# Layer norms, ridge-inverse low-rank attention with decaying state, and sign-weight FFN

A Trainium2 kernel in raw Bass, and a series of changes to it. Each change is traced through the code, then its result is given.

The kernel runs 32 chunks of 128 rows through layer norms, Gram matrices, block inverses with a ridge, a decayed state, the output projection with its residual, and a feed-forward part with sign weights. `plan` builds one list, `ORDER`, and the sync, gpsimd, scalar, vector and tensor engines each walk it, issuing whatever part of a step is theirs. Matmul results live in eight PSUM banks, handed over by the `filled` and `drained` semaphores whose counts `plan` records in `WHERE` and `BEFORE`. Some SBUF buffers are single (`x2`, `ysc`, `ht`), and others rotate over two or three slots (`hsplit`, `yo`, `x2b`). Explicit semaphore waits order every reuse, on the same engine as well as between engines.

## The inputs

The reference program's inputs, by name, type and shape:

~~~text
L0_attn_x: float32 [4, 1024, 256]
L0_attn_ln_g: float32 [256]
L0_attn_ln_b: float32 [256]
L0_attn_Wq: float32 [256, 1024]
L0_attn_Wk: float32 [256, 1024]
L0_attn_Wv: float32 [256, 1024]
L0_attn_Wo: float32 [1024, 256]
L0_ffn_w1: float32 [1024, 256]
L0_ffn_b1: float32 [1024]
L0_ffn_w2: float32 [256, 1024]
L0_ffn_b2: float32 [256]
~~~

## The kernel

This version passes the check below. Parts that the changes do not touch are left out, as marked.

~~~python
from contextlib import ExitStack
import concourse.bass as bass
from concourse import mybir
P = 128
ALU = mybir.AluOpType
ACT = mybir.ActivationFunctionType
AX = mybir.AxisListType
F32 = mybir.dt.float32
F16 = mybir.dt.float16
BATCH, SEQ, DM = 4, 1024, 256
HEADS, HD, RANK = 16, 64, 8
CHUNK = P
CPB = SEQ // CHUNK
NCH = BATCH * CPB
PAIRS = HEADS // 2
QUADS = 4
KT = DM // P
HALF = HD // 2
FF = 1024
FT = FF // P
BANK = 512
NBANKS = 8
RIDGE, LN_EPS, SCALE, DECAY = 1e-4, 1e-5, 0.125, 0.9
GROUPS = (1, 3) + (4,) * 7
FIRST = tuple(sum(GROUPS[:g]) for g in range(len(GROUPS)))
TURNS = tuple(range(NCH))
BANKS = dict(T=1, K=2, V=2, Q=2, G=2, FT=2, FB=1, SP=1, SX=1, SV=1, S=1, U=2, W=2, Y=2, YT=1, Z=2,
             NZ=1, WRA=2, WRB=2, OT=2, WO=1, Y3=1, HID=2, OUT=1)
PE_WEIGHT = dict(T=.25, K=3.45, V=3.45, Q=3.6, G=1.8, FT=.9, FB=.4, SP=.6, SX=.7, SV=.9, S=.5, U=.5, W=1.1, Y=.4, YT=.4,
                 Z=.4, NZ=.4, WRA=.4, WRB=.4, OT=1., WO=3.5, Y3=.3, HID=1.9, OUT=1.9)
ACT_WEIGHT = dict(T=.9, K=1.2, V=1.2, Q=1.2, G=1.2, FT=1.2, FB=.5, SP=.5, SX=1.8, SV=.6, S=.3, U=1.3, W=1.2, Y=.5, YT=.3,
                  Z=.6, NZ=.4, OT=1.2, Y3=.7, GE0=2.5, GE1=2.5)
DVE_WEIGHT = dict(WRA=.5, WRB=.5, WO=1.9, X3=1.3, LO0=.75, LO1=.75, OUT=.95)
SIDE_EVERY = 1.7
FFN_PIECES = 11
def pivot_weight(t):
    return .6 + .0021 * HALF * (HALF - 1 - t)
def plan():
    order, where, before = [], {}, {}
    held = [None] * NBANKS
    taken = [0] * NBANKS
    free = [0.0] * NBANKS
    now = dict(pe=22.0, act=22.0, dve=100.0)
    open_at = dict()
    staged, sweep_order, pivots = [], [], {}
    waiting = [(0, b) for b in range(BATCH)]
    small_at, spread_at, small_done = {}, {}, {}
    gram_at, schur_at, solve_at = {}, {}, {}
    def advance_dve():
        while True:
            for b, t in list(small_at.items()):
                if t <= now["pe"]:
                    del small_at[b]
                    order.append(("SML", b))
                    order.append(("MSTORE", b))
                    now["dve"] = max(now["dve"], t) + 8.0
                    spread_at[b] = now["dve"] + 3.0
            for b, t in list(spread_at.items()):
                if t <= now["pe"]:
                    del spread_at[b]
                    order.append(("MI", b))
                    small_done[b] = now["pe"] + 4.0
            ripe = [s for s in waiting if (gram_at, open_at)[s[0]].get(s[1], 1e9) <= now["pe"]]
            if ripe and len(staged) < 2:
                s = max(ripe, key=lambda s: (s[0], -s[1]))
                waiting.remove(s)
                sweep_order.append(s)
                j = len(sweep_order) - 1
                order.append(("SLOAD", j))
# ... lines 70 to 117 left out
    SCHUR = ("SP", "SX", "SV")
# ... lines 119 to 134 left out
    SOLVE = ("S", "U", "W", "Y", "YT", "Z")
    solve = dict(next=0, loaded=0)
    under_way = []
    def load_solve(c):
        if c < NCH and c == solve["loaded"] and solve_at.get(c // CPB, 1e9) <= now["pe"]:
            put("LS", c)
            solve["loaded"] += 1
# ... lines 142 to 164 left out
    def side():
        return schur_slot() or solve_slot()
    main = [0.0]
    def host(step, c):
        put(step, c)
        main[0] += PE_WEIGHT.get(step, 0.0)
        if main[0] >= SIDE_EVERY:
            main[0] = 0.0
            side()
# ... lines 174 to 183 left out
    def wait_for_batch(b):
        while b not in small_done or small_done[b] > now["pe"]:
            if not side():
                now["pe"] += 1.0
            advance_dve()
    turns = len(TURNS)
    factors = set()
    def load_factors(r):
        if 0 <= r < turns and r not in factors and ("Z", TURNS[r]) in where:
            put("LF", r)
            factors.add(r)
    for r in range(-2, turns + 3):
        def on(n):
            return 0 <= n < turns
# ... lines 198 to 231 left out
ORDER, SWEEPS, WHERE, BEFORE = plan()
def build(nc, x, ln_g, ln_b, Wq, Wk, Wv, Wo, w1, b1, w2, b2, out):
    x_chunks = x.rearrange("b s d -> (b s) d").rearrange("(c p) d -> p c d", p=P)
    out_chunks = out.rearrange("b s d -> (b s) d").rearrange("(c p) d -> c p d", p=P)
    def scratch(name, shape):
        return nc.dram_tensor(name, shape, F32, kind="Internal").ap()
# ... lines 238 to 245 left out
    with ExitStack() as ctx:
        def sb(name, shape, dt=F32):
            return ctx.enter_context(nc.sbuf_tensor(name, shape, dt))
        def sem(name):
            return ctx.enter_context(nc.semaphore(name))
        psum = ctx.enter_context(nc.psum_tensor("psum", [P, NBANKS * BANK], F32))
# ... lines 252 to 362 left out
        block = ctx.enter_context(nc.Block())
        def wait(eng, s, value):
            if value > 0:
                eng.wait_ge(s, value)
        def is_filled(step, c):
            k, n = WHERE[step, c]
            return filled[k], n + 1
        def is_drained(step, c):
            k, n = WHERE[step, c]
            return drained[k], n + 1
        def place(step, c):
            k = WHERE[step, c][0]
            return psum[:, BANK * k:BANK * (k + BANKS[step])]
        def fill(step, c):
            return filled[WHERE[step, c][0]]
        def drain(step, c):
            return drained[WHERE[step, c][0]]
        def pieces(t, width):
            return t.rearrange("p (h n) -> p h n", n=width)
        def rows(q):
            return slice(HALF * q, HALF * (q + 1))
        def side(a):
            return slice(HD * a, HD * (a + 1))
        def zm(t):
            return t[:, 0:4 * (HD + RANK)].rearrange("p (k n) -> p k n", n=HD + RANK)
        def y2t(t):
            return t[:, 4 * (HD + RANK):].rearrange("p (k n) -> p k n", n=HD)
        J = {s: j for j, s in enumerate(SWEEPS)}
        SWEEP_DMAS = (1, 4)
        PIV = 3
        PER_SWEEP = 1 + PIV * (HALF - 1) + 1
        @block.sync
        def _(sp):
# ... lines 396 to 409 left out
            sp.dma_start(b1c[:], b1.rearrange("(t p) -> p t", p=P), allow_slow_non_contiguous=True).then_inc(b1_loaded, 16)
            sp.dma_start(b2r[:], b2.rearrange("(a d) -> a d", a=1).broadcast_to([P, DM])).then_inc(b2_loaded, 16)
            def load_schur(c):
                b, n = c // CPB, c % 4
# ... lines 414 to 448 left out
            def load_factors(r):
                c = TURNS[r]
                wait(sp, f_stored[c % 2], 16 * (c // 2 + 1))
                if r >= 3:
                    sp.wait_ge(*is_filled("WRB", r - 3))
                sp.dma_start(fl[:, r % 3], f_d[c]).then_inc(fac_loaded[r % 3], 16)
            def load_residual(r):
                if r == 0:
                    for m in range(2):
                        sp.wait_ge(res_stored[m], 16 * len(GROUPS[m::2]))
                if r >= 2:
                    sp.wait_ge(*is_drained("WO", r - 2))
                sp.dma_start(resl[:, r % 2], res_d[TURNS[r]]).then_inc(res_loaded[r % 2], 16)
            for step, c in ORDER:
                if step == "G":
                    sp.wait_ge(*is_drained("G", c))
                    sp.dma_start(gc_d[c].rearrange("h r n -> r h n"), gc[:, c % 2]).then_inc(gc_stored[c % 2], 16)
                elif step == "LC":
                    load_schur(c)
                elif step == "SX":
                    sp.wait_ge(*is_drained("SX", c))
                    sp.dma_start(r_d[c], pt[:, c % 2]).then_inc(r_stored[c % 2], 16)
                elif step == "SV":
                    sp.wait_ge(*is_drained("SV", c))
                    sp.dma_start(sv_d[c], sv[:, c % 2]).then_inc(sv_stored[c % 2], 16)
                elif step == "LS":
                    load_solve(c)
                elif step == "Z":
                    sp.wait_ge(*is_drained("Z", c))
                    sp.dma_start(f_d[c], fac[:, c % 2]).then_inc(f_stored[c % 2], 16)
                elif step == "LF":
# ... lines 480 to 487 left out
                elif step == "OUT":
                    sp.wait_ge(o_done, c + 1)
                    sp.dma_start(out_chunks[TURNS[c]], yo[:, c % 2]).then_inc(out_stored[c % 2], 16)
            for n in range(2):
                sp.wait_ge(out_stored[n], 16 * NCH // 2)
        @block.gpsimd
        def _(pool):
            def load_x(g):
                pool.dma_start(xg[:, g % 2, 0:GROUPS[g]], x_chunks[:, FIRST[g]:FIRST[g] + GROUPS[g]]
                               ).then_inc(x_loaded[g % 2], 16)
            load_x(0)
            load_x(1)
            nc.gpsimd.memset(half_neg[:], -0.5).then_inc(consts_ready, 1)
            nc.gpsimd.memset(ident[:], 0.0).then_inc(eye_ready, 1)
            pool.wait_ge(eye_ready, 1)
            nc.gpsimd.affine_select(out=ident[:], in_=ident[:], compare_op=ALU.not_equal, fill=1.0, base=0,
                                    pattern=[[-1, P]], channel_multiplier=1).then_inc(eye_ready, 1)
            pool.wait_ge(consts_ready, 1)
            for g, size in enumerate(GROUPS):
                pool.wait_ge(veps_ready, 2 * g + 1)
                nc.gpsimd.tensor_tensor(rstd[:, 0:size], veps[:, 0:size], half_neg[:, 0:size], ALU.pow).then_inc(rstd_ready, 1)
                pool.wait_ge(veps_ready, 2 * g + 2)
                nc.gpsimd.tensor_tensor(rstd2[:, 0:size], veps2[:, 0:size], half_neg[:, 0:size], ALU.pow
                                        ).then_inc(rstd_ready, 1)
                pool.wait_ge(res_ready, g + 1)
                if g + 2 < len(GROUPS):
                    load_x(g + 2)
                pool.dma_start(res_d[FIRST[g]:FIRST[g] + size].rearrange("k p d -> p k d"), lng[:, g % 2, 0:size]
                               ).then_inc(res_stored[g % 2], 16)
                if g == 2:
                    nc.gpsimd.memset(ones[:], 1.0).then_inc(consts_ready, 1)
                if g == 3:
                    nc.gpsimd.memset(rr[:], 0.0).then_inc(cleared, 1)
                if g == 4:
                    nc.gpsimd.memset(lt[:], 0.0).then_inc(cleared, 1)
            def load_sweep(j):
                which, b = SWEEPS[j]
                if j >= 2:
                    pool.wait_ge(sweep_stored[j - 2], 16)
                else:
                    for n in range(2):
                        pool.wait_ge(res_stored[n], 16 * len(GROUPS[n::2]))
                buf = work[:, j % 2]
                nc.gpsimd.memset(buf[:, :, HALF:HD], 0.0).then_inc(work_cleared, 1)
                pool.wait_ge(work_cleared, 2 * j + 1)
                eye = sweep_mem[:, HALF * HD * (j % 2) + HALF:HALF * HD * (j % 2 + 1):HD + 1]
                nc.gpsimd.memset(eye, 1.0).then_inc(work_cleared, 1)
                if which == 0:
                    for n in range(2):
                        pool.wait_ge(gc_stored[n], 16 * CPB // 2 * (b + 1))
                    src = gc_d[CPB * b:CPB * (b + 1), :, :, 0:HALF].rearrange("c h (s r) n -> (c h s) r n", s=2)[:, 0:HALF]
                    pool.dma_start(buf[:, :, 0:HALF], src).then_inc(sweep_loaded[j], 16)
                else:
                    for n in range(2):
                        pool.wait_ge(sv_stored[n], 16 * CPB // 2 * (b + 1))
                    for s in range(PAIRS // 2):
                        src = sv_d[CPB * b:CPB * (b + 1), :, s, 0:HALF].rearrange("c (q i) n -> (c q) i n", q=QUADS)
                        pool.dma_start(buf[rows(s), :, 0:HALF], src).then_inc(sweep_loaded[j], 16)
            def store_sweep(j):
                which, b = SWEEPS[j]
                pool.wait_ge(inverted, j + 1)
                pool.dma_start((lead_d, comp_d)[which][b], work[:, j % 2]).then_inc(sweep_stored[j], 16)
            def load_small(b):
                if b:
                    pool.wait_ge(m_inverted, b)
                nc.gpsimd.memset(msw[:, :, RANK:], 0.0).then_inc(m_cleared, 1)
                pool.wait_ge(m_cleared, 2 * b + 1)
                flat = msw[:].rearrange("p i n -> p (i n)")
                nc.gpsimd.memset(flat[:, RANK::2 * RANK + 1], 1.0).then_inc(m_cleared, 1)
                for n in range(2):
                    pool.wait_ge(f_stored[n], 16 * CPB // 2 * (b + 1))
                src = f_d[CPB * b:CPB * (b + 1)].rearrange("c (q r) n -> (c q) r n", q=QUADS)
                for k in range(4):
                    cols = slice((HD + RANK) * k + HD, (HD + RANK) * (k + 1))
                    pool.dma_start(msw[rows(k), :, 0:RANK], src[:, 0:RANK, cols]).then_inc(m_loaded, 16)
            def store_small(b):
                pool.wait_ge(m_inverted, b + 1)
                pool.dma_start(minv_d[b], minv[:]).then_inc(minv_stored, 16)
            for step, c in ORDER:
                if step == "SLOAD":
                    load_sweep(c)
                elif step == "SSTORE":
                    store_sweep(c)
                elif step == "MLOAD":
                    load_small(c)
                elif step == "MSTORE":
                    store_small(c)
                elif step == "WO":
                    pool.wait_ge(ve3_ready, c + 1)
                    nc.gpsimd.tensor_tensor(rs3[:], ve3[:], half_neg[:, 0:1], ALU.pow).then_inc(rs3_ready, 1)
        @block.scalar
        def _(act):
            def place_eyes():
                act.wait_ge(eye_ready, 2)
                act.wait_ge(cleared, 2)
                for a in range(2):
                    sl = rows(2 * a + 1)
                    eye = ident[sl, sl].unsqueeze(1).broadcast_to([HALF, 2 * PAIRS, HALF])
                    nc.scalar.copy(rr[sl, :, :, HALF:].rearrange("p a h n -> p (a h) n"), eye).then_inc(eyes_placed, 1)
                    nc.scalar.copy(lt[sl].rearrange("p a h n -> p (a h) n"), eye).then_inc(eyes_placed, 1)
            def weights(n):
                if n == 0:
                    act.wait_ge(ffw_loaded, 32)
                if n < 4:
                    for t in range(2 * n, 2 * n + 2):
                        wait(act, abs_done, t)
                        nc.scalar.activation(absw[:, 0:DM], w1n[:, t], ACT.Abs, accum_out=alpha1[:, t:t + 1]).then_inc(abs_done, 1)
                elif n < 6:
                    t = n - 4
                    act.wait_ge(abs_done, FT + t)
                    nc.scalar.activation(absw, w2n[:, t], ACT.Abs, accum_out=alpha2[:, t:t + 1]
                                         ).then_inc(abs_done, 1)
                elif n < 10:
                    act.wait_ge(abs_done, FT + KT)
                    t = n - 6
                    part = w1n[:, 4 * t:4 * t + 4] if t < 2 else w2n[:, t - 2]
                    nc.scalar.activation(part, part, ACT.Sign).then_inc(sign_done, 1)
                else:
                    nc.scalar.mul(alpha1[:], alpha1[:], 1.0 / DM).then_inc(alpha_done, 1)
                    nc.scalar.mul(alpha2[:], alpha2[:], 1.0 / FF).then_inc(alpha_done, 1)
                    act.wait_ge(alpha_done, 2)
                    for t in range(KT):
                        nc.scalar.activation(diag[:, t], ident[:], ACT.Copy, scale=alpha2[:, t:t + 1]).then_inc(diag_done, 1)
                    nc.scalar.copy(ident16[:], ident[:]).then_inc(eye16_done, 1)
            def normalized(c):
                if c == 0:
                    act.wait_ge(consts_loaded, 32)
                act.wait_ge(*is_filled("T", c))
                for t in range(KT):
                    ins = nc.scalar.activation(xnt[:, c, t], place("T", c)[:, P * t:P * (t + 1)], ACT.Identity,
                                               scale=gain[:, t:t + 1], bias=bias[:, t:t + 1])
                ins.then_inc(drain("T", c), 1)
            def projected(step, c, n):
                act.wait_ge(*is_filled(step, c))
                if c:
                    act.wait_ge(*is_filled("G", c - 1))
                nc.scalar.copy(kv[:, n], place(step, c)).then_inc(drain(step, c), 1)
            def queries(r):
                act.wait_ge(*is_filled("Q", r))
                if r >= 2:
                    act.wait_ge(*is_filled("OT", r - 2))
                nc.scalar.copy(ql[:, r % 2].rearrange("p h r -> p (h r)"), place("Q", r)).then_inc(drain("Q", r), 1)
            def gram(c):
                act.wait_ge(*is_filled("G", c))
                wait(act, gc_stored[c % 2], 16 * (c // 2))
                nc.scalar.copy(gc[:, c % 2].rearrange("p h n -> p (h n)"), place("G", c)).then_inc(drain("G", c), 1)
            def signs(n):
                act.wait_ge(*is_filled("FT", n))
                if n < 2:
                    dst = s1t[:, n]
                else:
                    dst = s2t[:, 4 * (n - 2):4 * (n - 1)].rearrange("p t d -> p (t d)")
                nc.scalar.copy(dst, place("FT", n)).then_inc(drain("FT", n), 1)
            def leading_inverse(c):
                act.wait_ge(*is_filled("SP", c))
                wait(act, r_stored[c % 2], 16 * (c // 2))
                nc.scalar.copy(pt[:, c % 2].rearrange("p h n -> p (h n)"), place("SP", c)[:, 0:PAIRS * HALF]
                               ).then_inc(drain("SP", c), 1)
            def crosses(c):
                act.wait_ge(*is_filled("SX", c))
                if c >= 2:
                    act.wait_ge(*is_filled("SV", c - 2))
                src = place("SX", c)[:, 0:PAIRS * HALF]
                for a in range(2):
                    nc.scalar.mul(lt[rows(2 * a), c % 2].rearrange("p h n -> p (h n)"), src[rows(2 * a)], -1.0)
                for a in range(2):
                    ins = nc.scalar.mul(pt[rows(2 * a + 1), c % 2].rearrange("p h n -> p (h n)"), src[rows(2 * a + 1)], -1.0)
                ins.then_inc(drain("SX", c), 1)
            def complements(c):
                act.wait_ge(*is_filled("SV", c))
                wait(act, sv_stored[c % 2], 16 * (c // 2))
                nc.scalar.copy(sv[:, c % 2].rearrange("p s n -> p (s n)"), place("SV", c)[:, 0:12 * HALF]
                               ).then_inc(drain("SV", c), 1)
            def comp_inverse(c):
                act.wait_ge(*is_filled("S", c))
                if c >= 2:
                    act.wait_ge(*is_filled("U", c - 2))
                nc.scalar.copy(st[:, c % 2].rearrange("p s n -> p (s n)"), place("S", c)[:, 0:4 * HALF]
                               ).then_inc(drain("S", c), 1)
            def lower_rows(c):
                act.wait_ge(*is_filled("U", c))
                if c >= 2:
                    act.wait_ge(*is_filled("W", c - 2))
                src = place("U", c).rearrange("p (u n) -> p u n", u=2)[:, :, 0:4 * HD].rearrange("p u (s n) -> p u s n", n=HD)
                for a in range(2):
                    sl = rows(2 * a + 1)
                    ins = nc.scalar.copy(cu[sl, c % 2].rearrange("p (s u) n -> p u s n", u=2), src[sl])
                ins.then_inc(drain("U", c), 1)
            def solved(c):
                act.wait_ge(*is_filled("W", c))
                if c >= 2:
                    act.wait_ge(*is_filled("Z", c - 2))
                nc.scalar.copy(ww[:, c % 2, :, 0:HD], pieces(place("W", c), HD)).then_inc(drain("W", c), 1)
            def basis_rows(c):
                act.wait_ge(*is_filled("Y", c))
                wait(act, f_stored[c % 2], 16 * (c // 2))
                src = place("Y", c).rearrange("p (b n) -> p b n", b=2)[:, :, 0:2 * HD].rearrange("p b (n e) -> p n b e", e=HD)
                nc.scalar.copy(y2t(fac[:, c % 2]).rearrange("p (n b) e -> p n b e", b=2), src).then_inc(drain("Y", c), 1)
            def basis(c):
                act.wait_ge(*is_filled("YT", c))
                src = place("YT", c)[:, 0:2 * P].rearrange("p (n q r) -> p n q r", n=2, q=QUADS)[:, :, :, 0:RANK]
                dst = ww[:, c % 2].rearrange("p (n w q) k -> p n w q k", n=2, w=2)[:, :, 0, :, HD:]
                nc.scalar.copy(dst, src).then_inc(drain("YT", c), 1)
            def factors(c):
                act.wait_ge(*is_filled("Z", c))
                src = place("Z", c).rearrange("p (b n) -> p b n", b=2)[:, :, 0:2 * (HD + RANK)].rearrange(
                    "p b (n e) -> p n b e", e=HD + RANK)
                nc.scalar.copy(zm(fac[:, c % 2]).rearrange("p (n b) e -> p n b e", b=2), src).then_inc(drain("Z", c), 1)
            def applied(r):
                act.wait_ge(*is_filled("NZ", r))
                if r >= 2:
                    act.wait_ge(*is_filled("WRB", r - 2))
                nc.scalar.copy(nz[:, r % 2].rearrange("p k n -> p (k n)"), place("NZ", r)[:, 0:4 * HD]
                               ).then_inc(drain("NZ", r), 1)
            def attended(r):
                act.wait_ge(*is_filled("OT", r))
                if r >= 2:
                    act.wait_ge(*is_filled("WO", r - 2))
                else:
                    act.wait_ge(*is_filled("G", NCH - 1))
                nc.scalar.mul(ot[:, r % 2], place("OT", r), SCALE).then_inc(drain("OT", r), 1)
            def turned(r):
                act.wait_ge(*is_filled("Y3", r))
                if r:
                    act.wait_ge(*is_filled("HID", r - 1))
                nc.scalar.copy(y3t[:].rearrange("p a t r -> p (a t r)"), place("Y3", r)).then_inc(drain("Y3", r), 1)
            def gelu(r, n):
# ... lines 715 to 718 left out
                if n == 0:
                    act.wait_ge(*is_filled("HID", r))
                wait(act, low_done, 2 * (r - 1) + n + 1)
                for t in range(4 * n, 4 * n + 4):
                    nc.scalar.activation(ht[:, P * t:P * (t + 1)], place("HID", r)[:, P * t:P * (t + 1)], ACT.Gelu,
                                         scale=alpha1[:, t:t + 1], bias=b1c[:, t:t + 1]).then_inc(gelu_done, 1)
                if r >= 2:
                    act.wait_ge(*is_filled("OUT", r - 2))
                act.wait_ge(gelu_done, FT * r + 4 * n + 4)
                nc.scalar.copy(hsplit[:, r % 2, 0, 4 * n:4 * n + 4].rearrange("p t r -> p (t r)"),
                               ht[:, BANK * n:BANK * (n + 1)]).then_inc(drain("HID", r) if n else high_done, 1)
            for step, c in ORDER:
                if step == "T":
# ... lines 732 to 777 left out
        def _(dve):
            V = nc.vector
            dve.wait_ge(consts_ready, 1)
            step_of = [0]
            def link(ins):
                step_of[0] += 1
                ins.then_inc(ln_step, 1)
            def settle():
                dve.wait_ge(ln_step, step_of[0])
            def statistics(src, size, moments, var_eps):
                for k in range(size):
                    link(V.bn_stats(stats[:, k], src[:, k]))
                settle()
                for k in range(size):
                    link(V.bn_aggr(moments[:, k], stats[:, k]))
                settle()
                V.tensor_scalar(var_eps[:, 0:size], moments[:, 0:size, 1], LN_EPS, None, ALU.add).then_inc(veps_ready, 1)
            for g, size in enumerate(GROUPS):
                n = g % 2
# ... lines 797 to 806 left out
                for k in range(size):
                    V.tensor_scalar(xhat[:, FIRST[g] + k], lng[:, n, k], mv2[:, k, 0:1], rstd2[:, k:k + 1],
                                    ALU.subtract, ALU.mult).then_inc(hat_done, 1)
                dve.wait_ge(hat_done, FIRST[g] + size)
                V.tensor_tensor(lng[:, n, 0:size], lng[:, n, 0:size], xg[:, n, 0:size], ALU.add).then_inc(res_ready, 1)
            def pivot(j, t):
                a = work[:, j % 2]
                base = PER_SWEEP * j
                if t == 0:
# ... lines 816 to 818 left out
                    dg = sweep_mem[:, HALF * HD * (j % 2):HALF * HD * (j % 2 + 1):HD + 1]
                    V.tensor_scalar(dg, dg, RIDGE, None, ALU.add).then_inc(swept, 1)
                done = base + 1 + PIV * t
                dve.wait_ge(swept, done)
                V.reciprocal(rd[:, t:t + 1], a[:, t, t:t + 1]).then_inc(swept, 1)
                if t < HALF - 1:
# ... lines 825 to 832 left out
                    rest = a[:, t + 1:HALF, t + 1:t + 1 + HALF]
                    V.tensor_tensor(rest, rest, tile, ALU.subtract).then_inc(swept, 1)
                else:
                    dve.wait_ge(swept, done + 1)
                    V.tensor_tensor(a[:, :, 0:HALF], a[:, :, HALF:HD], rd[:].unsqueeze(2).broadcast_to([P, HALF, HALF]),
                                    ALU.mult).then_inc(inverted, 1)
            def small(b):
# ... lines 840 to 842 left out
                for t in range(RANK - 1):
                    done = base + PIV * t
                    m = RANK - 1 - t
                    tile = mouter[:, 0:m * RANK].rearrange("p (i n) -> p i n", i=m)
                    wait(dve, m_step, done)
                    V.reciprocal(mrd[:, t:t + 1], msw[:, t, t:t + 1]).then_inc(m_step, 1)
                    dve.wait_ge(m_step, done + 1)
# ... lines 850 to 853 left out
                    dve.wait_ge(m_step, done + 2)
                    rest = msw[:, t + 1:RANK, t + 1:t + 1 + RANK]
                    V.tensor_tensor(rest, rest, tile, ALU.subtract).then_inc(m_step, 1)
                done = base + PIV * (RANK - 1)
                dve.wait_ge(m_step, done)
                V.reciprocal(mrd[:, RANK - 1:RANK], msw[:, RANK - 1, RANK - 1:RANK]).then_inc(m_step, 1)
                dve.wait_ge(m_step, done + 1)
                low = msw[:, :, RANK:]
                V.tensor_tensor(msw[:, :, 0:RANK], low, mrd[:].unsqueeze(2).broadcast_to([P, RANK, RANK]), ALU.mult
                                ).then_inc(m_step, 1)
                dve.wait_ge(m_step, done + 2)
                turned = [msw[:, :, RANK * n:RANK * (n + 1)].rearrange("p t i -> p i t") for n in range(2)]
                V.tensor_tensor(mprod[:], turned[1].unsqueeze(2).broadcast_to([P, RANK, RANK, RANK]),
                                turned[0].unsqueeze(1).broadcast_to([P, RANK, RANK, RANK]), ALU.mult).then_inc(m_step, 1)
                dve.wait_ge(m_step, done + 3)
                if b:
                    dve.wait_ge(minv_stored, 16 * b)
                V.tensor_reduce(minv[:], mprod[:], AX.X, ALU.add).then_inc(m_inverted, 1)
            def decay(r, h):
                step = ("WRA", "WRB")[h]
                dve.wait_ge(*is_filled(step, r))
                src = place(step, r).rearrange("p (q n) -> p q n", q=2)[:, :, 0:2 * HD]
                new, old = (state[:, n % 2, BANK // 2 * h:BANK // 2 * (h + 1)].rearrange("p (q n) -> p q n", q=2)
                            for n in (r, r - 1))
                if r >= 2:
                    dve.wait_ge(*is_filled("OT", r - 2))
                if TURNS[r] % CPB == 0:
                    V.tensor_copy(new, src).then_inc(drain(step, r), 1)
                else:
                    dve.wait_ge(*is_drained(step, r - 1))
                    V.scalar_tensor_tensor(out=new, in0=old, scalar=DECAY, in1=src, op0=ALU.mult, op1=ALU.add
                                           ).then_inc(drain(step, r), 1)
            def attention_out(r):
                if r == 0:
                    for m in range(2):
                        dve.wait_ge(gc_stored[m], 16 * NCH // 2)
                    dve.wait_ge(b2_loaded, 16)
                    dve.wait_ge(*is_drained("FB", 0))
                dve.wait_ge(*is_filled("WO", r))
                dve.wait_ge(res_loaded[r % 2], 16 * (r // 2 + 1))
                V.tensor_tensor(x2, place("WO", r)[:, 0:DM], resl[:, r % 2], ALU.add).then_inc(drain("WO", r), 1)
                dve.wait_ge(*is_drained("WO", r))
                V.bn_stats(st3[:], x2).then_inc(ln3_step, 1)
                dve.wait_ge(ln3_step, 4 * r + 1)
                V.bn_aggr(mv3[:], st3[:]).then_inc(ln3_step, 1)
                dve.wait_ge(ln3_step, 4 * r + 2)
                V.tensor_scalar(ve3[:], mv3[:, 1:2], LN_EPS, None, ALU.add).then_inc(ve3_ready, 1)
                V.tensor_tensor(x2b[:, r % 3], x2, b2r[:], ALU.add).then_inc(x2b_done, 1)
            def third_norm(r):
                dve.wait_ge(rs3_ready, r + 1)
                V.tensor_scalar(x3, x2, mv3[:, 0:1], rs3[:], ALU.subtract, ALU.mult).then_inc(ln3_step, 1)
                if r:
                    dve.wait_ge(*is_filled("Y3", r - 1))
                V.tensor_scalar(x3split[:, 0], x2, mv3[:, 0:1], rs3[:], ALU.subtract, ALU.mult).then_inc(ln3_step, 1)
                dve.wait_ge(ln3_step, 4 * r + 4)
                V.tensor_tensor(x3split[:, 1], x3, x3split[:, 0], ALU.subtract).then_inc(x3_ready, 1)
            def low(r, n):
                if n == 0:
                    dve.wait_ge(high_done, r + 1)
                else:
                    dve.wait_ge(*is_drained("HID", r))
                t = slice(4 * n, 4 * n + 4)
                V.tensor_tensor(hsplit[:, r % 2, 1, t].rearrange("p t r -> p (t r)"), ht[:, BANK * n:BANK * (n + 1)],
                                hsplit[:, r % 2, 0, t].rearrange("p t r -> p (t r)"), ALU.subtract).then_inc(low_done, 1)
            def finish(r):
                dve.wait_ge(*is_filled("OUT", r))
                V.tensor_tensor(ysc, place("OUT", r)[:, 0:DM], alpha2r[:], ALU.mult).then_inc(drain("OUT", r), 1)
                dve.wait_ge(*is_drained("OUT", r))
                dve.wait_ge(x2b_done, r + 1)
                wait(dve, out_stored[r % 2], 16 * (r // 2))
                V.tensor_tensor(yo[:, r % 2], ysc, x2b[:, r % 3], ALU.add).then_inc(o_done, 1)
            for step, c in ORDER:
                if step == "PIV":
                    pivot(*c)
                elif step == "SML":
                    small(c)
                elif step == "WRA":
                    decay(c, 0)
                elif step == "WRB":
                    decay(c, 1)
                elif step == "WO":
                    attention_out(c)
                elif step == "X3":
                    third_norm(c)
                elif step == "LO0":
                    low(c, 0)
                elif step == "LO1":
                    low(c, 1)
                elif step == "OUT":
                    finish(c)
        @block.tensor
        def _(pe):
            mm = nc.tensor.matmul
            def begin(step, c):
                for held, e in BEFORE[step, c]:
                    pe.wait_ge(*is_drained(held, e))
                return place(step, c)
            def transpose_input(c):
                if c == 0:
                    pe.wait_ge(eye_ready, 2)
                dst = begin("T", c)
                pe.wait_ge(hat_done, c + 1)
                for t in range(KT):
                    ins = nc.tensor.transpose(dst[:, P * t:P * (t + 1)], xhat[:, c, P * t:P * (t + 1)], ident[:])
                ins.then_inc(fill("T", c), 1)
            def project(step, c, n):
                if c == 0:
                    pe.wait_ge(qkv_loaded[n], 16)
                dst = begin(step, c)
                pe.wait_ge(*is_drained("T", c))
                for half in range(2):
                    cols = slice(BANK * half, BANK * (half + 1))
                    for t in range(KT):
                        ins = mm(dst[:, cols], xnt[:, c, t], wqkv[:, n, t, cols], start=t == 0, stop=t == KT - 1)
                ins.then_inc(fill(step, c), 1)
            def queries(r):
                if r == 0:
                    pe.wait_ge(qkv_loaded[2], 16)
                dst = begin("Q", r)
                for h in range(PAIRS):
                    cols = slice(P * h, P * (h + 1))
                    for t in range(KT):
                        ins = mm(dst[:, cols], wqkv[:, 2, t, cols], xnt[:, TURNS[r], t], start=t == 0, stop=t == KT - 1)
                ins.then_inc(fill("Q", r), 1)
            def gram(c):
                dst = begin("G", c)
                pe.wait_ge(*is_drained("K", c))
                pe.wait_ge(*is_drained("V", c))
                for h in range(PAIRS):
                    for a in range(2):
                        cols = side(2 * h + a)
                        ins = mm(dst[side(a), P * h:P * (h + 1)], kv[:, 0, cols], kv[:, :, cols], start=True, stop=True)
                ins.then_inc(fill("G", c), 1)
# ... lines 987 to 997 left out
            def spread_alpha():
                dst = begin("FB", 0)
                pe.wait_ge(diag_done, 2)
                pe.wait_ge(consts_ready, 2)
                mm(dst[:, 0:DM], ones[:], diag[:].rearrange("p t d -> p (t d)"), start=True, stop=True
                   ).then_inc(fill("FB", 0), 1)
            def leading_inverse(c):
                dst = begin("SP", c)
                pe.wait_ge(schur_loaded[c % 4], 48 * (c // 4 + 1))
                for h in range(PAIRS):
                    for a in range(2):
                        sl = rows(2 * a)
                        ins = mm(dst[sl, HALF * h:HALF * (h + 1)], lp[sl, c % 2, h, HALF:], lp[sl, c % 2, h, 0:HALF],
                                 start=True, stop=True)
                ins.then_inc(fill("SP", c), 1)
            def crosses(c):
                dst = begin("SX", c)
                pe.wait_ge(*is_drained("SP", c))
                for h in range(PAIRS):
                    at = slice(HALF * h, HALF * (h + 1))
# ... lines 1018 to 1024 left out
            def complements(c):
                if c == 0:
                    pe.wait_ge(eyes_placed, 4)
                dst = begin("SV", c)
                pe.wait_ge(*is_drained("SX", c))
                for h in range(PAIRS):
                    at = slice(3 * HALF * (h // 2), 3 * HALF * (h // 2 + 1))
# ... lines 1032 to 1035 left out
            def comp_inverse(c):
                dst = begin("S", c)
                pe.wait_ge(solve_loaded[c % 2], 80 * (c // 2 + 1))
                for s in range(PAIRS // 2):
                    for q in range(QUADS):
                        sl = rows(q)
                        ins = mm(dst[sl, HALF * s:HALF * (s + 1)], lps[sl, c % 2, s, HALF:], lps[sl, c % 2, s, 0:HALF],
                                 start=True, stop=True)
                ins.then_inc(fill("S", c), 1)
            def lower_rows(c):
                dst = begin("U", c)
                pe.wait_ge(*is_drained("S", c))
                for s in range(PAIRS // 2):
                    for q in range(QUADS):
                        at = BANK * (q % 2) + HD * s
                        ins = mm(dst[rows(q | 1), at:at + HD], st[rows(q), c % 2, s], vv[rows(q), c % 2, s],
                                 start=True, stop=True)
                ins.then_inc(fill("U", c), 1)
            def solved(c):
                dst = begin("W", c)
                pe.wait_ge(*is_drained("U", c))
                for q in range(QUADS):
                    for turned in range(2):
# ... lines 1059 to 1066 left out
            def basis_rows(c):
                dst = begin("Y", c)
                pe.wait_ge(*is_drained("W", c))
                for n in range(2):
                    for q in range(QUADS):
# ... lines 1072 to 1076 left out
            def basis(c):
                dst = begin("YT", c)
                pe.wait_ge(*is_drained("Y", c))
                src = fac[:, c % 2, 4 * (HD + RANK):]
                for n in range(2):
                    ins = nc.tensor.transpose(dst[:, P * n:P * (n + 1)], src[:, P * n:P * (n + 1)], ident[:])
                ins.then_inc(fill("YT", c), 1)
            def factors(c):
                dst = begin("Z", c)
                pe.wait_ge(*is_drained("YT", c))
                for n in range(2):
                    for q in range(QUADS):
# ... lines 1089 to 1105 left out
            def operator(r, half):
                step = ("WRA", "WRB")[half]
                dst = begin(step, r)
                pe.wait_ge(*is_drained("NZ", r))
                for n in range(2):
                    for a in range(2):
# ... lines 1112 to 1118 left out
            def attend(r):
                dst = begin("OT", r)
                pe.wait_ge(*is_drained("Q", r))
                pe.wait_ge(*is_drained("WRA", r))
                pe.wait_ge(*is_drained("WRB", r))
                for q in range(QUADS):
                    for n in range(2):
# ... lines 1126 to 1130 left out
            def project_out(r):
                if r == 0:
                    pe.wait_ge(wo_loaded, 64)
                dst = begin("WO", r)
                pe.wait_ge(*is_drained("OT", r))
                for h in range(PAIRS):
                    at = BANK * (h % 2) + P * (h // 2)
                    ins = mm(dst[:, 0:DM], ot[:, r % 2, at:at + P], wo[:, h], start=h == 0, stop=h == PAIRS - 1)
                ins.then_inc(fill("WO", r), 1)
            def turn(r):
                if r == 0:
# ... lines 1142 to 1149 left out
            def hidden(r):
                if r == 0:
                    for n in range(4):
                        pe.wait_ge(*is_drained("FT", n))
                dst = begin("HID", r)
                pe.wait_ge(*is_drained("Y3", r))
                for t in range(FT):
                    for k in range(KT):
                        for part in range(2):
                            ins = mm(dst[:, P * t:P * (t + 1)], s1t[:, k, P * t:P * (t + 1)], y3t[:, part, k],
                                     start=k + part == 0, stop=k + part == KT)
                ins.then_inc(fill("HID", r), 1)
            def output(r):
                dst = begin("OUT", r)
                for n in range(2):
                    pe.wait_ge(low_done, 2 * r + n + 1)
                    for t in range(4 * n, 4 * n + 4):
                        for part in range(2):
                            ins = mm(dst[:, 0:DM], hsplit[:, r % 2, part, t], s2t[:, t], start=t + part == 0,
                                     stop=t + part == FT)
                ins.then_inc(fill("OUT", r), 1)
# ... lines 1171 to 1219 left out
_INS = ["L0_attn_x", "L0_attn_ln_g", "L0_attn_ln_b", "L0_attn_Wq", "L0_attn_Wk", "L0_attn_Wv", "L0_attn_Wo",
        "L0_ffn_w1", "L0_ffn_b1", "L0_ffn_w2", "L0_ffn_b2"]
def kernel(**inputs):
# ... lines 1223 to 1228 left out
    for name in _INS:
        a = _np.ascontiguousarray(inputs[name])
        arrays[f"in_{name}_dram"] = a
        args.append(nc.dram_tensor(f"in_{name}_dram", a.shape, _mybir.dt.from_np(a.dtype), kind="ExternalInput").ap())
    args.append(nc.dram_tensor("out_0_dram", (BATCH, SEQ, DM), _mybir.dt.float32, kind="ExternalOutput").ap())
# ... lines 1234 to 1237 left out
~~~

## The check

Each version is built for the chip and then run in the instruction-level simulator with its race detector on. The run must end, and the outputs must be finite and agree with the reference within bounds. A version can fail by a data race (a PSUM bank conflict among them), a semaphore race, a deadlock, NaN or inf, wrong values, a read of memory that it has not written, or a refusal by the build. The simulator fills memory that was never written with NaN and refuses most reads of bytes that still belong to an earlier tile.

## Change 1, to the kernel above

~~~diff
--- before.py
+++ after.py
@@ -30,7 +30,7 @@
                  Z=.4, NZ=.4, WRA=.4, WRB=.4, OT=1., WO=3.5, Y3=.3, HID=1.9, OUT=1.9)
 ACT_WEIGHT = dict(T=.9, K=1.2, V=1.2, Q=1.2, G=1.2, FT=1.2, FB=.5, SP=.5, SX=1.8, SV=.6, S=.3, U=1.3, W=1.2, Y=.5, YT=.3,
                   Z=.6, NZ=.4, OT=1.2, Y3=.7, GE0=2.5, GE1=2.5)
-DVE_WEIGHT = dict(WRA=.5, WRB=.5, WO=1.9, X3=1.3, LO0=.75, LO1=.75, OUT=.95)
+DVE_WEIGHT = dict(WRA=.5, WRB=.5, WO=1.5, X3=1.3, OUT=.95)
 SIDE_EVERY = 1.7
 FFN_PIECES = 11
 def pivot_weight(t):
@@ -563,6 +563,21 @@
             def store_small(b):
                 pool.wait_ge(m_inverted, b + 1)
                 pool.dma_start(minv_d[b], minv[:]).then_inc(minv_stored, 16)
+            def biased(r):
+                if r == 0:
+                    pool.wait_ge(b2_loaded, 16)
+                pool.wait_ge(*is_drained("WO", r))
+                wait(pool, o_done, r - 2)
+                nc.gpsimd.tensor_tensor(x2b[:, r % 3], x2, b2r[:], ALU.add).then_inc(x2b_done, 1)
+            def low(r, n):
+                if n == 0:
+                    pool.wait_ge(high_done, r + 1)
+                else:
+                    pool.wait_ge(*is_drained("HID", r))
+                t = slice(4 * n, 4 * n + 4)
+                nc.gpsimd.tensor_tensor(hsplit[:, r % 2, 1, t].rearrange("p t r -> p (t r)"), ht[:, BANK * n:BANK * (n + 1)],
+                                        hsplit[:, r % 2, 0, t].rearrange("p t r -> p (t r)"), ALU.subtract
+                                        ).then_inc(low_done, 1)
             for step, c in ORDER:
                 if step == "SLOAD":
                     load_sweep(c)
@@ -575,6 +590,11 @@
                 elif step == "WO":
                     pool.wait_ge(ve3_ready, c + 1)
                     nc.gpsimd.tensor_tensor(rs3[:], ve3[:], half_neg[:, 0:1], ALU.pow).then_inc(rs3_ready, 1)
+                    biased(c)
+                elif step == "LO0":
+                    low(c, 0)
+                elif step == "LO1":
+                    low(c, 1)
         @block.scalar
         def _(act):
             def place_eyes():
@@ -887,10 +907,10 @@
                 if r == 0:
                     for m in range(2):
                         dve.wait_ge(gc_stored[m], 16 * NCH // 2)
-                    dve.wait_ge(b2_loaded, 16)
                     dve.wait_ge(*is_drained("FB", 0))
                 dve.wait_ge(*is_filled("WO", r))
                 dve.wait_ge(res_loaded[r % 2], 16 * (r // 2 + 1))
+                wait(dve, x2b_done, r)
                 V.tensor_tensor(x2, place("WO", r)[:, 0:DM], resl[:, r % 2], ALU.add).then_inc(drain("WO", r), 1)
                 dve.wait_ge(*is_drained("WO", r))
                 V.bn_stats(st3[:], x2).then_inc(ln3_step, 1)
@@ -898,7 +918,6 @@
                 V.bn_aggr(mv3[:], st3[:]).then_inc(ln3_step, 1)
                 dve.wait_ge(ln3_step, 4 * r + 2)
                 V.tensor_scalar(ve3[:], mv3[:, 1:2], LN_EPS, None, ALU.add).then_inc(ve3_ready, 1)
-                V.tensor_tensor(x2b[:, r % 3], x2, b2r[:], ALU.add).then_inc(x2b_done, 1)
             def third_norm(r):
                 dve.wait_ge(rs3_ready, r + 1)
                 V.tensor_scalar(x3, x2, mv3[:, 0:1], rs3[:], ALU.subtract, ALU.mult).then_inc(ln3_step, 1)
@@ -907,14 +926,6 @@
                 V.tensor_scalar(x3split[:, 0], x2, mv3[:, 0:1], rs3[:], ALU.subtract, ALU.mult).then_inc(ln3_step, 1)
                 dve.wait_ge(ln3_step, 4 * r + 4)
                 V.tensor_tensor(x3split[:, 1], x3, x3split[:, 0], ALU.subtract).then_inc(x3_ready, 1)
-            def low(r, n):
-                if n == 0:
-                    dve.wait_ge(high_done, r + 1)
-                else:
-                    dve.wait_ge(*is_drained("HID", r))
-                t = slice(4 * n, 4 * n + 4)
-                V.tensor_tensor(hsplit[:, r % 2, 1, t].rearrange("p t r -> p (t r)"), ht[:, BANK * n:BANK * (n + 1)],
-                                hsplit[:, r % 2, 0, t].rearrange("p t r -> p (t r)"), ALU.subtract).then_inc(low_done, 1)
             def finish(r):
                 dve.wait_ge(*is_filled("OUT", r))
                 V.tensor_tensor(ysc, place("OUT", r)[:, 0:DM], alpha2r[:], ALU.mult).then_inc(drain("OUT", r), 1)
@@ -935,10 +946,6 @@
                     attention_out(c)
                 elif step == "X3":
                     third_norm(c)
-                elif step == "LO0":
-                    low(c, 0)
-                elif step == "LO1":
-                    low(c, 1)
                 elif step == "OUT":
                     finish(c)
         @block.tensor
~~~

This change moves the `x2b` add and both `low` subtractions from the vector engine to gpsimd, moves the `b2_loaded` wait with them, and adjusts `DVE_WEIGHT`. Two things are to be checked: whether `x2` and each `x2b` slot are overwritten only after their last readers, and whether `finish` writes `ysc` only after the previous turn's `yo` add has read it.

`attention_out(r)` writes `x2`. Its readers are `bn_stats`, the two `tensor_scalar` lines of `third_norm(r)`, and now `biased(r)` on gpsimd. `third_norm(r)` waits for `ln3_step` `4 * r + 4` behind its two reads, and `wait(dve, x2b_done, r)` holds each write until the previous `biased` has read. Slot `r % 3` of `x2b` was last read by `finish(r - 3)`, which takes `o_done` to r - 2, the value `biased(r)` awaits. This place holds.

`ysc` is one buffer. `finish(30)` writes it after a single wait, `is_filled("OUT", 30)`. Behind that stand `low_done` 62, now raised by gpsimd, then `gelu` and `hidden`. The `yo` add of `finish(29)` reads `ysc` and takes `o_done` to 30, but gpsimd's furthest wait, in `biased(31)`, is for 29.

That wait lets turn 31's `WO` and `X3` go ahead of `finish(29)`. With `low` gone, the vector queue then holds only `finish` steps. `is_drained("OUT", 29)` covers just the multiply before the add, so the next write of `ysc` is unordered against the add's read.

Verdict: it fails with a data race.

Result: the version failed with a data race.

~~~text
RaceCondition: Single-core race (core 0)
WRITE(gc) without proper synchronization with prior op READ(gc) which is DVE instruction #1435, but this WRITE is only synchronized with DVE instructions through #1434.
Prior Instruction I-6732 : DVE TensorTensor wait:S[out_stored1]>=224 out=[dt.float32@yo_set+256:[[512, 128], [1, 256]]] in=[dt.float32@gc_set+1536:[[2048, 128], [1, 256]], dt.float32@x2b_set+512:[[768, 128], [1, 256]]] op=AluOpType.add  update:S[o_done]++1
Current Instruction I-6734 : DVE TensorTensor wait:S[filled4]>=129 out=[dt.float32@gc_set+1536:[[2048, 128], [1, 256]]] in=[dt.float32@psum_set+2048:[[4096, 128], [1, 256]], dt.float32@alpha2r_set:[[256, 128], [1, 256]]] op=AluOpType.mult  update:S[drained4]++1
~~~

## Change 2, to the kernel above

~~~diff
--- before.py
+++ after.py
@@ -30,7 +30,7 @@
                  Z=.4, NZ=.4, WRA=.4, WRB=.4, OT=1., WO=3.5, Y3=.3, HID=1.9, OUT=1.9)
 ACT_WEIGHT = dict(T=.9, K=1.2, V=1.2, Q=1.2, G=1.2, FT=1.2, FB=.5, SP=.5, SX=1.8, SV=.6, S=.3, U=1.3, W=1.2, Y=.5, YT=.3,
                   Z=.6, NZ=.4, OT=1.2, Y3=.7, GE0=2.5, GE1=2.5)
-DVE_WEIGHT = dict(WRA=.5, WRB=.5, WO=1.9, X3=1.3, LO0=.75, LO1=.75, OUT=.95)
+DVE_WEIGHT = dict(WRA=.5, WRB=.5, WO=1.5, X3=1.3, OUT=.95)
 SIDE_EVERY = 1.7
 FFN_PIECES = 11
 def pivot_weight(t):
@@ -563,6 +563,21 @@
             def store_small(b):
                 pool.wait_ge(m_inverted, b + 1)
                 pool.dma_start(minv_d[b], minv[:]).then_inc(minv_stored, 16)
+            def biased(r):
+                if r == 0:
+                    pool.wait_ge(b2_loaded, 16)
+                pool.wait_ge(*is_drained("WO", r))
+                wait(pool, o_done, r - 2)
+                nc.gpsimd.tensor_tensor(x2b[:, r % 3], x2, b2r[:], ALU.add).then_inc(x2b_done, 1)
+            def low(r, n):
+                if n == 0:
+                    pool.wait_ge(high_done, r + 1)
+                else:
+                    pool.wait_ge(*is_drained("HID", r))
+                t = slice(4 * n, 4 * n + 4)
+                nc.gpsimd.tensor_tensor(hsplit[:, r % 2, 1, t].rearrange("p t r -> p (t r)"), ht[:, BANK * n:BANK * (n + 1)],
+                                        hsplit[:, r % 2, 0, t].rearrange("p t r -> p (t r)"), ALU.subtract
+                                        ).then_inc(low_done, 1)
             for step, c in ORDER:
                 if step == "SLOAD":
                     load_sweep(c)
@@ -575,6 +590,11 @@
                 elif step == "WO":
                     pool.wait_ge(ve3_ready, c + 1)
                     nc.gpsimd.tensor_tensor(rs3[:], ve3[:], half_neg[:, 0:1], ALU.pow).then_inc(rs3_ready, 1)
+                    biased(c)
+                elif step == "LO0":
+                    low(c, 0)
+                elif step == "LO1":
+                    low(c, 1)
         @block.scalar
         def _(act):
             def place_eyes():
@@ -891,6 +911,7 @@
                     dve.wait_ge(*is_drained("FB", 0))
                 dve.wait_ge(*is_filled("WO", r))
                 dve.wait_ge(res_loaded[r % 2], 16 * (r // 2 + 1))
+                wait(dve, x2b_done, r)
                 V.tensor_tensor(x2, place("WO", r)[:, 0:DM], resl[:, r % 2], ALU.add).then_inc(drain("WO", r), 1)
                 dve.wait_ge(*is_drained("WO", r))
                 V.bn_stats(st3[:], x2).then_inc(ln3_step, 1)
@@ -898,7 +919,6 @@
                 V.bn_aggr(mv3[:], st3[:]).then_inc(ln3_step, 1)
                 dve.wait_ge(ln3_step, 4 * r + 2)
                 V.tensor_scalar(ve3[:], mv3[:, 1:2], LN_EPS, None, ALU.add).then_inc(ve3_ready, 1)
-                V.tensor_tensor(x2b[:, r % 3], x2, b2r[:], ALU.add).then_inc(x2b_done, 1)
             def third_norm(r):
                 dve.wait_ge(rs3_ready, r + 1)
                 V.tensor_scalar(x3, x2, mv3[:, 0:1], rs3[:], ALU.subtract, ALU.mult).then_inc(ln3_step, 1)
@@ -907,16 +927,9 @@
                 V.tensor_scalar(x3split[:, 0], x2, mv3[:, 0:1], rs3[:], ALU.subtract, ALU.mult).then_inc(ln3_step, 1)
                 dve.wait_ge(ln3_step, 4 * r + 4)
                 V.tensor_tensor(x3split[:, 1], x3, x3split[:, 0], ALU.subtract).then_inc(x3_ready, 1)
-            def low(r, n):
-                if n == 0:
-                    dve.wait_ge(high_done, r + 1)
-                else:
-                    dve.wait_ge(*is_drained("HID", r))
-                t = slice(4 * n, 4 * n + 4)
-                V.tensor_tensor(hsplit[:, r % 2, 1, t].rearrange("p t r -> p (t r)"), ht[:, BANK * n:BANK * (n + 1)],
-                                hsplit[:, r % 2, 0, t].rearrange("p t r -> p (t r)"), ALU.subtract).then_inc(low_done, 1)
             def finish(r):
                 dve.wait_ge(*is_filled("OUT", r))
+                wait(dve, o_done, r)
                 V.tensor_tensor(ysc, place("OUT", r)[:, 0:DM], alpha2r[:], ALU.mult).then_inc(drain("OUT", r), 1)
                 dve.wait_ge(*is_drained("OUT", r))
                 dve.wait_ge(x2b_done, r + 1)
@@ -935,10 +948,6 @@
                     attention_out(c)
                 elif step == "X3":
                     third_norm(c)
-                elif step == "LO0":
-                    low(c, 0)
-                elif step == "LO1":
-                    low(c, 1)
                 elif step == "OUT":
                     finish(c)
         @block.tensor
~~~

This change moves the `x2b` add and the `low` subtractions from the vector engine to gpsimd, adds waits on `x2b_done` and `o_done`, and adjusts `DVE_WEIGHT`. Two things are to be checked: whether those waits order every reuse of `x2`, `x2b` and `ysc`, and whether gpsimd's waits in `biased` and `low` can all be met in `ORDER` beside `load_sweep` and `store_small`.

`biased(r - 1)` reads `x2`, and `attention_out(r)` overwrites it only after `wait(dve, x2b_done, r)`, that is, after r finished adds. The vector engine's own reads in `third_norm` end before its wait for `ln3_step` `4 * r + 4`. Slot `r % 3` of `x2b` was last read by `finish(r - 3)`, which takes `o_done` to r - 2, the value `biased(r)` awaits. `finish(r)` writes `ysc` after `wait(dve, o_done, r)`, and the `yo` add of turn r - 1 raises that count to r. All three reuses are ordered.

All engines walk one `ORDER`. `ve3_ready` r + 1 is raised behind the vector engine's wait on `is_drained("WO", r)`, so that wait in `biased` is already met. Three slots already need `OUT` of turn r - 3 ahead of `WO` of turn r. `low` waits on `gelu(r, 0)` and `gelu(r, 1)`, whose `low_done` waits name turn r - 1. `load_sweep` waits on `G` or `SV` stores, and `MSTORE` is appended right behind `SML`. None of these needs a later gpsimd step.

Verdict: it passes the check.

Result: the version passed the check.

## Change 3, on top of change 2

~~~diff
--- before.py
+++ after.py
@@ -907,7 +907,6 @@
                 if r == 0:
                     for m in range(2):
                         dve.wait_ge(gc_stored[m], 16 * NCH // 2)
-                    dve.wait_ge(b2_loaded, 16)
                     dve.wait_ge(*is_drained("FB", 0))
                 dve.wait_ge(*is_filled("WO", r))
                 dve.wait_ge(res_loaded[r % 2], 16 * (r // 2 + 1))
~~~

This change removes the vector engine's `b2_loaded` wait from `attention_out`, while gpsimd keeps its own in `biased`. Two things are to be checked: whether every read of `b2r` comes after a wait on `b2_loaded` on the engine that reads it, and whether the remaining waits in `attention_out` order everything else that it reads and writes, `x2` included.

One sync DMA fills `b2r` and raises `b2_loaded` by 16. In the version it starts from, `attention_out` ends with the `ve3` line and never touches `b2r`; the add that reads it stands in `biased` on gpsimd. `biased(0)` runs `pool.wait_ge(b2_loaded, 16)` ahead of that add, and every later `biased` follows on the same queue. Each read of `b2r` therefore comes after the load.

At `r == 0` the vector engine still waits for 256 on each `gc_stored`, which is 16 stores of 16, and for `is_drained("FB", 0)`. Each turn waits for `is_filled("WO", r)` and `res_loaded[r % 2]` before reading the bank and `resl`. `x2` is overwritten after `x2b_done` r, and `third_norm(r - 1)` has waited for `ln3_step` 4r behind its reads of `x2` and `mv3`. `bn_stats`, `bn_aggr` and the `ve3` line follow `is_drained("WO", r)`, `4 * r + 1` and `4 * r + 2`. The previous `ve3` was read before `rs3_ready` r, awaited by `third_norm(r - 1)`. Nothing here leaned on the deleted line.

Verdict: it passes the check.

Result: the version passed the check.

## Change 4, on top of change 3

~~~diff
--- before.py
+++ after.py
@@ -918,6 +918,7 @@
                 V.bn_aggr(mv3[:], st3[:]).then_inc(ln3_step, 1)
                 dve.wait_ge(ln3_step, 4 * r + 2)
                 V.tensor_scalar(ve3[:], mv3[:, 1:2], LN_EPS, None, ALU.add).then_inc(ve3_ready, 1)
+                V.tensor_tensor(x2b[:, r % 3], x2, b2r[:], ALU.add).then_inc(x2b_done, 1)
             def third_norm(r):
                 dve.wait_ge(rs3_ready, r + 1)
                 V.tensor_scalar(x3, x2, mv3[:, 0:1], rs3[:], ALU.subtract, ALU.mult).then_inc(ln3_step, 1)
~~~

This change adds an `x2b` add with an `x2b_done` increment to the vector engine's `attention_out`, while gpsimd's `biased` keeps its own. Two things are to be checked: whether the vector engine reads `b2r` only after its load has landed, and whether each `x2b` slot has ordered writers and `x2b_done` reaches the counts that `attention_out` and `finish` wait for only when they mean it.

The new add reads `b2r` on the vector engine, which has no `b2_loaded` wait. It does wait for `res_loaded[0]` 16, raised by a sync load issued after the one for `b2r`. The `resl` load spans 128 partitions and so uses 16 DMA engines. The DMA page of the Trainium skill says each engine's increment lands only after every earlier write from that engine, so `b2r` has landed. The first place holds.

In turn 0 the vector engine raises `ve3_ready` and then issues its add into `x2b[:, 0]`. gpsimd passes `ve3_ready` 1, computes `rs3` and enters `biased(0)`. There it waits for `b2_loaded` and `is_drained("WO", 0)`, both settled before that add, and `o_done` is skipped because r - 2 is negative. It never waits on `x2b_done`, so both engines write slot 0 with no order between them.

A second fault follows: `x2b_done` now rises twice per turn, so `attention_out(1)` can pass its wait for 1 while `biased(0)` still reads `x2`. The slot clash in turn 0 comes first.

Verdict: it fails with a data race.

Result: the version failed with a data race.

~~~text
RaceCondition: Single-core race (core 0)
WRITE(x2b) without proper synchronization with prior op WRITE(x2b) which is DVE instruction #776, but this WRITE is only synchronized with DVE instructions through #775.
Prior Instruction I-5169 : DVE TensorTensor out=[dt.float32@x2b_set:[[768, 128], [1, 256]]] in=[dt.float32@gc_set+1024:[[2048, 128], [1, 256]], dt.float32@b2r_set:[[256, 128], [1, 256]]] op=AluOpType.add  update:S[x2b_done]++1
Current Instruction I-1133 :  PL TensorTensor wait:S[drained6]>=60 out=[dt.float32@x2b_set:[[768, 128], [1, 256]]] in=[dt.float32@gc_set+1024:[[2048, 128], [1, 256]], dt.float32@b2r_set:[[256, 128], [1, 256]]] op=AluOpType.add  update:S[x2b_done]++1
~~~

## Change 5, to the kernel above

~~~diff
--- before.py
+++ after.py
@@ -887,7 +887,6 @@
                 if r == 0:
                     for m in range(2):
                         dve.wait_ge(gc_stored[m], 16 * NCH // 2)
-                    dve.wait_ge(b2_loaded, 16)
                     dve.wait_ge(*is_drained("FB", 0))
                 dve.wait_ge(*is_filled("WO", r))
                 dve.wait_ge(res_loaded[r % 2], 16 * (r // 2 + 1))
~~~

This change removes the `b2_loaded` wait from `attention_out`, which still adds `b2r` into `x2b` on the vector engine. Two things are to be checked: whether the waits on `gc_stored`, `FB`, `WO` and `res_loaded` order the load of `b2r` before that add, and whether everything else that `attention_out` reads and writes at `r == 0` stays ordered without the removed wait.

Sync issues the load of `b2r` before it enters its loop over `ORDER`. The load of `resl` for turn 0 is issued inside that loop, on the same queue, and spans 128 partitions. The DMA page of the Trainium skill gives such a copy 16 engines, and says an engine's increment lands only after every earlier write from that engine. `res_loaded[0]` reaches 16 only when all 16 engines have posted theirs, so every engine that wrote part of `b2r` has finished it. `attention_out(0)` waits for exactly that count ahead of the `x2b` add.

`b2_loaded` is raised by the load of `b2r` alone, and `resl` has its own count, so for `attention_out` the deleted line served only `b2r`. The write of `x2` still follows both `gc_stored` counts of 256, `FB`, `is_filled("WO", 0)` and `res_loaded[0]`. `bn_stats`, `bn_aggr` and `ve3` follow `is_drained("WO", 0)`, `ln3_step` 1 and 2. Slot 0 of `x2b` is fresh, and `finish(0)` waits for `x2b_done` 1. `third_norm(0)` waits for `ln3_step` 4, raised behind the add on a strict FIFO queue, which closes the add's read of `x2`.

Verdict: it passes the check.

Result: the version passed the check.
